# A change to a kernel

A Trainium2 kernel in raw Bass. Each change is traced through the code before it is run; then its result is given, and at the end why.

## The inputs

From the reference program:

~~~python
kernel_name = 'mk_prb_d1_jaxref_r8_9a3f7e'
_drawn_inputs = setup_inputs
def setup_inputs(seed: int=0):
    np.random.seed(seed)
    _w = jnp.asarray
    def _L0_attn_setup():
        import jax, jax.numpy as jnp
        import numpy as np
        B, S, E, H = (4, 256, 128, 16)
        D = E // H
        def _split_heads(x):
            b, s, _ = x.shape
            return x.reshape(b, s, H, D).transpose(0, 2, 1, 3)
        key = jax.random.key(seed)
        ks = jax.random.split(key, 6)
        scale = 1.0 / np.sqrt(E)
        return {'inputs': jax.random.normal(ks[0], (B, S, E), dtype=jnp.float32), 'Wq': jax.random.normal(ks[1], (E, E), dtype=jnp.float32) * scale, 'bq': jnp.zeros((E,), dtype=jnp.float32), 'Wk': jax.random.normal(ks[2], (E, E), dtype=jnp.float32) * scale, 'bk': jnp.zeros((E,), dtype=jnp.float32), 'Wv': jax.random.normal(ks[3], (E, E), dtype=jnp.float32) * scale, 'bv': jnp.zeros((E,), dtype=jnp.float32), 'Wo': jax.random.normal(ks[4], (E, E), dtype=jnp.float32) * scale, 'bo': jnp.zeros((E,), dtype=jnp.float32)}
    _L0_attn_in = _L0_attn_setup()
    def _L0_ffn_setup():
        import jax, jax.numpy as jnp
        import numpy as np
        TOP_K = 2
        key = jax.random.key(seed)
        k0, k1, k2, k3, k4 = jax.random.split(key, 5)
        B, S, D, H, E = (4, 256, 128, 256, 8)
        x = jax.random.normal(k0, (B, S, D), dtype=jnp.float32)
        router_w = jax.random.normal(k1, (E, D), dtype=jnp.float32) * D ** (-0.5)
        w_gate = jax.random.normal(k2, (E, D, H), dtype=jnp.float32) * D ** (-0.5)
        w_up = jax.random.normal(k3, (E, D, H), dtype=jnp.float32) * D ** (-0.5)
        w_down = jax.random.normal(k4, (E, H, D), dtype=jnp.float32) * H ** (-0.5)
        return {'x': x, 'router_w': router_w, 'w_gate': w_gate, 'w_up': w_up, 'w_down': w_down}
    _L0_ffn_in = _L0_ffn_setup()
    _d = {'L0_attn_inputs': _L0_attn_in['inputs'], 'L0_attn_Wq': _L0_attn_in['Wq'], 'L0_attn_bq': _L0_attn_in['bq'], 'L0_attn_Wk': _L0_attn_in['Wk'], 'L0_attn_bk': _L0_attn_in['bk'], 'L0_attn_Wv': _L0_attn_in['Wv'], 'L0_attn_bv': _L0_attn_in['bv'], 'L0_attn_Wo': _L0_attn_in['Wo'], 'L0_attn_bo': _L0_attn_in['bo'], 'L0_ffn_router_w': _L0_ffn_in['router_w'], 'L0_ffn_w_gate': _L0_ffn_in['w_gate'], 'L0_ffn_w_up': _L0_ffn_in['w_up'], 'L0_ffn_w_down': _L0_ffn_in['w_down']}
    _x0 = _d['L0_attn_inputs']
    _d['L0_attn_inputs'] = jax.random.normal(jax.random.fold_in(jax.random.key(seed), 1), (4, 1024, 128), dtype=_x0.dtype)
    del _x0
    return _d
def setup_inputs(seed=0):
    import zlib
    import numpy as np
    out = dict(_drawn_inputs(seed))
    spreads = {'L0_attn_bq': (0.0, 0.8),
     'L0_attn_bk': (0.0, 0.8),
     'L0_attn_bv': (0.0, 0.1),
     'L0_attn_bo': (0.0, 0.1)}
    factors = {}
    for name, (base, spread) in spreads.items():
        noise = np.random.default_rng([zlib.crc32(name.encode()), seed]).standard_normal(out[name].shape)
        drawn = base * np.exp(spread * noise) if base else spread * noise
        out[name] = jnp.asarray(drawn.astype(out[name].dtype))
    for name, factor in factors.items():
        out[name] = (out[name] * factor).astype(out[name].dtype)
    return out
~~~

## The kernel

This version passes the check below. Parts that the changes do not touch are left out, as marked.

~~~python
from contextlib import ExitStack
import numpy as np
import concourse.bass as bass
from concourse import mybir
F32 = mybir.dt.float32
F32R = mybir.dt.float32r
I32 = mybir.dt.int32
U32 = mybir.dt.uint32
BF16 = mybir.dt.bfloat16
ALU = mybir.AluOpType
ACT = mybir.ActivationFunctionType
AX = mybir.AxisListType
P = 128
B, S, E = 4, 1024, 128
H = 16
D = E // H
NE = 8
F = 256
T = B * S
NT = T // P
CH = 512
NC = T // CH
TPC = CH // P
KT = S // P
# ... lines 25 to 32 stand in the diff
NPB = 4
NQ = 4
XW = E + 4
SCALE = float(np.float32(1.0) / np.sqrt(np.float32(D)))
# ... lines 37 to 42 left out
TILES = 2 * NT + NE
FF0 = 28
LOADS = 16 * 8
STEPS = ((0, 0, 1, 0), (0, 1, 1, 1), (1, 0, 0, 0), (1, 1, 0, 1))
LAST_STEPS = ((0, 0, 1, 0), (0, 1, 0, 0), (1, 0, 1, 1), (1, 1, 0, 1))
def steps_of(u):
    return LAST_STEPS if u >= LAST_S else STEPS
# ... lines 50 to 55 stand in the diff
AT_AT = {KT * (PPB * b + PPB) + LV + 2: b for b in range(B)}
YO_AT = {KT * (PPB * b + PPB) + LV + 3: b for b in range(B)}
UNITS = range(-LX, U + LV + 4)
REST = range(2, NC)
# ... lines 60 to 67 left out
SUM_AT = {U - 4 + b: b for b in range(B)}
RANKS_AT = -1
MATCH_AT = {7 + i: i for i in range(12)}
# ... lines 71 to 92 stand in the diff
            x_no["ranks",] = len(x_no)
        if u == IDX_AT:
# ... lines 95 to 105 stand in the diff
        ctx.enter_context(nc.allow_non_contiguous_dma(reason="bias columns"))
        def sb(name, shape, dt=F32):
            return ctx.enter_context(nc.sbuf_tensor(name, shape, dt))
        def sem(name):
            return ctx.enter_context(nc.semaphore(name))
        def sems(name, n=2):
            return [sem(f"{name}{k}") for k in range(n)]
        def dram(name, shape, dt):
            return nc.dram_tensor(name, shape, dt).ap()
# ... lines 115 to 118 left out
        x_sb = sb("x_sb", [P, NT, XW])
        v_all = sb("v_all", [P, NT, H, VC])
        qk = [sb(f"qk{s}", [P, 2, S], F32R) for s in range(NQ)]
        probs = sb("probs", [P, NPB, 2, 2, CH])
        stage = sb("stage", [P, 3, 2, 2, CH])
        qk_st, hi_st, lo_st = (stage[:, k] for k in range(3))
        in_tiles = (stage[:, :, :, :, :].rearrange("p k s z t -> p (k s z t)").bitcast(BF16)[:, 0:2 * NT * 2 * TILES]
                    .rearrange("p (k n w t) -> p k n w t", k=2, n=NT, w=2))
        gu_w = sb("gu_w", [P, 2, 2, F])
        dn_w = sb("dn_w", [P, 2, F // P, E])
        attn = sb("attn", [P, 2, 2, TPC, E])
        y_acc = sb("y_acc", [P, NT, E])
# ... lines 131 to 145 left out
        attn_T = sb("attn_T", [P, 2 * TPC, P])
        o_sb = sb("o_sb", [P, 2, CH])
        recip = sb("recip", [P, 2, TPC, 4])
        maxima = sb("maxima", [P, 2, KT, 2])
        m_parts = sb("m_parts", [P, 2, 2, 2, KT])
        m_rows = sb("m_rows", [32, 2, P])
        xg = sb("xg", [P, 4, XW])
        xg_T = sb("xg_T", [P, 2, P])
        gate_is = sb("gate_is", [P, 2, 2])
        gate = sb("gate", [P, 4])
        gu = sb("gu", [P, 2, 2, F])
        th = sb("th", [P, 2, F])
        gxu = sb("gxu", [P, F])
        hid = sb("hid", [P, 2, F])
        result = sb("result", [P, 3, E])
        xnT = sb("xnT", [P, NC, CH])
# ... lines 162 to 165 left out
        bcol = sb("bcol", [P, 4])
# ... lines 167 to 169 left out
        ident = sb("ident", [P, P])
        rank = sb("rank", [P, NE])
        before = sb("before", [P, P], BF16)
# ... lines 173 to 181 left out
        tile_f = sb("tile_f", [P, TILES])
        tile_expert = sb("tile_expert", [P, TILES], I32)
        slot_f = sb("slot_f", [P, 2, NT])
        slot_i = sb("slot_i", [P, 2, 2, NT], I32)
# ... lines 186 to 195 stand in the diff
        x_in, proj_in, small_in, wo_in = sems("x_in", B), sem("proj_in"), sem("small_in"), sem("wo_in")
        ident_step, const_step, before_step = (sem(n) for n in ("ident_step", "const_step", "before_step"))
        zeros_ready, filled_up, pads_ready, pv_zero = (
            sem(n) for n in ("zeros_ready", "filled_up", "pads_ready", "pv_zero"))
        stat_done, mom_step, var_ready, std_ready, rstd_ready = (sem(n) for n in ("stat_done", "mom_step", "var_ready", "std_ready", "rstd_ready"))
        rw_T, rw_ready, bv_ready, bo_ps, bo_ready = (sem(n) for n in ("rw_T", "rw_ready", "bv_ready", "bo_ps", "bo_ready"))
        xn_ready, xn_rest, lg_ps, iota_ready, acc_set, added = (sem(n) for n in ("xn_ready", "xn_rest", "lg_ps", "iota_ready", "acc_set", "added"))
        lg_ready, hi_ready, lo_ready = (sem(n) for n in ("lg_ready", "hi_ready", "lo_ready"))
        parts_stored = sems("parts_stored", NC)
        chosen_ready, gexp_in, gexp_out, routed, rows_ready = (sem(n) for n in (
            "chosen_ready", "gexp_in", "gexp_out", "routed", "rows_ready"))
        rows_stored, acc_in, sum_step = sem("rows_stored"), sems("acc_in", B), sem("sum_step")
        slots_known, match_step, tiles_ready, places_ready, idx_step, idx_ready = (sem(n) for n in (
            "slots_known", "match_step", "tiles_ready", "places_ready", "idx_step", "idx_ready"))
        qk_in, s_filled, s_read, x_filled, x_read = sems("qk_in", NQ), sem("s_filled"), sem("s_read"), sem("x_filled"), sem("x_read")
        pv_done, o_out, recip_ready = sem("pv_done"), sem("o_out"), sem("recip_ready")
# ... lines 212 to 220 stand in the diff
        @block.sync
        def _(sp):
            def load_x(b):
                n = NT // B
                sp.dma_start(x_sb[:, b * n:(b + 1) * n, 0:E], x_t[:, b * n:(b + 1) * n, :]).then_inc(x_in[b], 16)
            load_x(0)
            sp.dma_start(wq[:, :], Wq).then_inc(proj_in, 16)
            sp.dma_start(wk[:, :], Wk).then_inc(proj_in, 16)
# ... lines 229 to 242 left out
            def load_pair(p):
# ... lines 244 to 246 left out
                for c in range(2 * b, 2 * b + 2):
                    sp.wait_ge(parts_stored[c], 80)
                t = slice(b * S, (b + 1) * S)
                for h in range(2) if p > 0 else (0,):
                    for a in range(2):
                        r = slice(64 * h + 16 * a, 64 * h + 16 * a + 16)
                        sp.dma_start(qk[s][r, 0, :].bitcast(F32),
                                     q_dram[h0 + h, :, :, t].rearrange("k d t -> (k d) t")).then_inc(qk_in[s], 16)
# ... lines 255 to 261 stand in the diff
            def expert_of(t):
                return nc.values_load(tile_expert[0:1, t:t + 1], engines=[mybir.EngineType.SP], min_val=0, max_val=NE - 1,
                                      skip_runtime_bounds_check_because="it counts how many of seven ends are passed")
            def load_gate_up(t):
                if t >= 2:
                    sp.wait_ge(s_filled, s_full("up", t - 2))
                e = expert_of(t)
                sp.dma_start(gu_w[:, t % 2, 0, :], w_gate[bass.ds(e, 1)].rearrange("a d f -> (a d) f")).then_inc(gu_in[t % 2], 16)
# ... lines 270 to 279 left out
            for u in UNITS:
# ... lines 281 to 300 left out
                if u - 1 in EXPERT_AT:
                    job, c = EXPERT_AT[u - 1]
# ... lines 303 to 318 left out
            sp.wait_ge(y_out, 16 * (B + 1))
        @block.gpsimd
        def _(pool):
            pool.memset(ident[:, :], 0.0).then_inc(ident_step, 1)
            pool.wait_ge(ident_step, 1)
            pool.affine_select(out=ident[:, :], in_=ident[:, :], compare_op=ALU.not_equal, fill=1.0, base=0,
                               pattern=[[-1, P]], channel_multiplier=1).then_inc(ident_step, 1)
            pool.wait_ge(ident_step, 2)
# ... lines 327 to 333 stand in the diff
            pool.wait_ge(iota_ready, 2)
# ... lines 335 to 352 left out
            def number_tiles(k):
# ... lines 354 to 358 left out
                pool.tensor_tensor(one, one, row_b[:, 0:1].rearrange("p (n a) -> p n a", a=1).broadcast_to([P, NT, TILES]),
                                   ALU.mult).then_inc(tiles_ready, 1)
# ... lines 361 to 366 stand in the diff
                pool.indirect_dma_start(out=xg[:, t % 4, :], out_offset=None, in_=rows_dram,
                                        in_offset=bass.IndirectOffsetOnAxis(ap=idx[:, t:t + 1], axis=0)).then_inc(xg_in[t % 4], 16)
# ... lines 369 to 372 left out
            def gate_of(t):
# ... lines 374 to 380 stand in the diff
                pool.wait_ge(gate_step, 2 * t + 2)
                pool.tensor_tensor(gate[:, s:s + 1], gate_is[:, 1, 0:1], gate_is[:, 1, 1:2], ALU.add).then_inc(gate_ready, 1)
# ... lines 383 to 389 stand in the diff
                if t >= 2:
                    pool.wait_ge(s_filled, s_full("rows", t))
# ... lines 392 to 405 stand in the diff
                    add_result(t - 1)
                if t + 3 < TILES:
                    fetch_rows(t + 3)
            add_result(TILES - 1)
        @block.scalar
        def _(act):
            act.dma_start(bcol[:, 0:1], bq.rearrange("(e a) -> e a", a=1)).then_inc(small_in, 16)
            act.dma_start(bcol[:, 1:2], bk.rearrange("(e a) -> e a", a=1)).then_inc(small_in, 16)
# ... lines 414 to 421 left out
            def norm(c):
                if c == REST[0]:
                    act.wait_ge(rstd_ready, 2)
                for j in range(TPC):
                    n = c * TPC + j
# ... lines 427 to 450 stand in the diff
                    if c + 1 < NC:
                        norm(c + 1)
                if job == "q":
# ... lines 454 to 476 left out
            for a in range(2):
                r = slice(64 + 16 * a, 64 + 16 * a + 16)
                act.dma_start(qk[0][r, 0, :].bitcast(F32), q_dram[1, :, :, 0:S].rearrange("k d t -> (k d) t")).then_inc(qk_in[0], 16)
                act.dma_start(qk[0][r, 1, :].bitcast(F32), k_dram[1, a:a + 2, :, 0:S].rearrange("k d t -> (k d) t")).then_inc(qk_in[0], 16)
            def gate_exp():
                act.wait_ge(gexp_in, 1)
                act.activation(gm[:, 2], gm[:, 1], ACT.Exp).then_inc(gexp_out, 1)
# ... lines 484 to 528 stand in the diff
                if job == "gate":
                    take_gate(c)
# ... lines 531 to 559 stand in the diff
                if u in EV_AT:
                    take_out(EV_AT[u])
                if u in MT_AT:
                    take_shift(MT_AT[u])
# ... lines 564 to 569 left out
        def _(dve):
# ... lines 571 to 591 left out
            def norm(c):
                for j in range(TPC):
                    n = c * TPC + j
                    dve.tensor_scalar(x_sb[:, n, 0:E], x_sb[:, n, 0:E], mom[:, 0, n:n + 1], mom[:, 1, n:n + 1],
                                      ALU.subtract, ALU.mult).then_inc(xn_ready, 1)
            def upper(c):
                s = c % 2
# ... lines 599 to 605 stand in the diff
                        dve.wait_ge(hi_ready, 2 * c + z + 1)
                        dve.tensor_tensor(lo_st[:, s, z, :], qk_st[:, s, z, :], hi_st[:, s, z, :], ALU.subtract).then_inc(lo_ready, 1)
            def statistics(b):
                dve.wait_ge(x_in[b], 16)
                for n in range(b * NT // B, (b + 1) * NT // B):
                    dve.bn_stats(stats[:, n, :], x_sb[:, n, 0:E]).then_inc(stat_done, 1)
            statistics(0)
            dve.wait_ge(stat_done, NT // B)
# ... lines 614 to 648 left out
            def route(part):
# ... lines 650 to 652 left out
                last = slot_map[:, 0, :, NT - 1:NT].rearrange("p e n -> p (e n)")
# ... lines 654 to 716 left out
            def match_tiles(i):
# ... lines 718 to 722 left out
                dve.tensor_tensor(in_tiles[:, k, n, 1, :], iota_b[:, 0:TILES].rearrange("p (a t) -> p a t", a=1).broadcast_to([P, 16, TILES]),
                                  tile_of[:, k, n].rearrange("p (n a) -> p n a", a=1).broadcast_to([P, 16, TILES]),
                                  ALU.is_equal).then_inc(match_step, 1)
# ... lines 726 to 732 stand in the diff
                                  ALU.is_equal).then_inc(places_ready, 1)
            def take_idx():
                i = X_NO["idx",]
# ... lines 736 to 739 left out
                dve.scalar_tensor_tensor(idx_f, two[:, 0, :], float(P), idx_f, ALU.mult, ALU.add).then_inc(x_read, 1)
# ... lines 741 to 758 left out
            def divide(p):
# ... lines 760 to 762 left out
                dve.reciprocal(recip[:, s], o[:, :, :, D:D + 1].rearrange("p n j a -> p n (j a)")).then_inc(recip_ready, 1)
                dve.wait_ge(recip_ready, p + 1)
                if hp == 0 and b >= 2:
                    dve.wait_ge(s_filled, s_full("at", b - 2, 1))
                for q in range(2):
                    ins = dve.tensor_tensor(attn[:, b % 2, q, :, 16 * hp:16 * hp + 16].rearrange("p n (h d) -> p n h d", d=D),
                                            o[:, :, q:4:2, 0:D],
                                            recip[:, s, :, q:4:2].rearrange("p n (h a) -> p n h a", a=1)
# ... lines 771 to 781 stand in the diff
                dve.wait_ge(acc_in[b], 16)
                if b == 0:
                    dve.wait_ge(bo_ready, 1)
                dve.tensor_tensor(x_sb[:, n, 0:E], x_sb[:, n, 0:E],
# ... lines 786 to 792 stand in the diff
                    for h in range(2):
                        reduce(u + LX, h)
                    if (u + LX) % KT == KT - 1:
# ... lines 796 to 819 left out
        def _(pe):
# ... lines 821 to 854 stand in the diff
                mm.then_inc(lg_ps, 1)
            def chunk_job(job, c):
                if job == "turn":
# ... lines 858 to 886 left out
            def fill(i):
                if i == 1:
                    pe.wait_ge(lg_ready, 1)
                for _ in range(FILL):
                    mm = pe.matmul(ps[:, 7, CH - P:CH], ident[:, :], ident[:, :], start=True, stop=True)
                if i == len(FILL_AT) - 1:
                    mm.then_inc(filled_up, 1)
            def ranks():
                pe.wait_ge(chosen_ready, 1)
                pe.wait_ge(before_step, 2)
                bank = x_room(X_NO["ranks",])
# ... lines 898 to 900 left out
            def slot_rows():
                bank = x_room(X_NO["idx",])
                pe.wait_ge(places_ready, 8)
                pe.wait_ge(tiles_ready, 4)
                for k in range(2):
                    for n in range(NT):
                        mm = pe.matmul(ps[:, bank, 0:2 * TILES], at_places[:, k, n, :], in_tiles[:, k, n, :, :].rearrange("p w t -> p (w t)"),
                                       start=(k == 0 and n == 0), stop=(k == 1 and n == NT - 1))
                mm.then_inc(x_filled, 1)
            def x_room(i):
# ... lines 911 to 914 left out
                elif i >= 2:
                    pe.wait_ge(x_read, i - 1)
# ... lines 917 to 933 stand in the diff
                mm = pe.matmul(ps[:, x_bank(i) + k, :], t[r, 0, qt * P:(qt + 1) * P], t[r, 1, k * CH:(k + 1) * CH],
                               start=True, stop=True)
                if k == 1:
# ... lines 937 to 943 stand in the diff
                    else:
                        pe.wait_ge(o_out, p)
                n, h0 = (p // PPB) * KT + kt, 2 * (p % PPB)
                for h in range(2):
                    for q in range(2):
                        j = 2 * h + q
                        mm = pe.matmul(ps[32 * j:32 * j + VC, 7, :], v_all[:, n, h0 + h, :], probs[:, v % NPB, q, h, :],
                                       start=(kt == 0), stop=(kt == KT - 1))
# ... lines 952 to 958 stand in the diff
                bank = x_room(X_NO["out", p])
# ... lines 960 to 1001 stand in the diff
            for u in UNITS:
                for n, (mh, k, sh, q) in enumerate(steps_of(u)):
                    for job in CHUNK_AT.get((u, n), ()):
# ... lines 1005 to 1016 stand in the diff
                    turn_shift(MT_AT[u])
# ... lines 1018 to 1030 left out
def kernel(**inputs):
# ... lines 1032 to 1035 left out
    for name in _INS:
        a = np.ascontiguousarray(inputs[name])
        arrays[name] = a
        args.append(nc.dram_tensor(name, a.shape, mybir.dt.from_np(a.dtype), kind="ExternalInput").ap())
# ... lines 1040 to 1042 left out
~~~

## The check

Each version is built for the chip and then run in the instruction-level simulator with its race detector on. The run must end, and the outputs must be finite and agree with the reference within bounds. A version can fail by a data race, a semaphore race, a deadlock, NaN or inf, wrong values, a read of memory that it has not written, or a refusal by the build. The simulator fills memory that was never written with NaN and refuses most reads of bytes that still belong to an earlier tile.

## Change 1, to the kernel above

~~~diff
--- before.py
+++ after.py
@@ -25,8 +25,7 @@
 NP = B * H // 2
 PPB = H // 2
 U = NP * KT
-ROWS_M = 34
-ROWS_S = 36
+ROWS = 64
 VC = D + 1
 LX = 11
 LV = 2
@@ -50,6 +49,7 @@
 EXPERT_AT = {FF0 + 3 * c: ("rows", c) for c in range(TILES + 2)}
 for _t in range(TILES):
     EXPERT_AT[FF0 + 3 * _t + 1], EXPERT_AT[FF0 + 3 * _t + 2] = ("gate", _t), ("up", _t)
+HALF_NO = {EXPERT_AT[u]: n for n, u in enumerate(sorted(EXPERT_AT))}
 MT_AT = {KT * p + KT - LX: p for p in range(NP)}
 EV_AT = {KT * p + KT - 1 + LV: p for p in range(NP)}
 OT_AT = {KT * p + KT + LV: p for p in range(NP)}
@@ -71,22 +71,33 @@
 IDX_AT = 24
 LAST_S = U - LX
 def numbers():
-    s_no, x_no = {}, {}
+    opened, filled, read, x_no = [], [], [], {}
+    def plain(job):
+        for order in (opened, filled, read):
+            order.append(job)
     for job in (("turn", 0), ("turn", 1), ("q", 0), ("k", 0), ("v", 0), ("q", 1), ("k", 1), ("v", 1)):
-        s_no[job] = len(s_no)
+        plain(job)
     for u in UNITS:
-        for n, (mh, _, sh, q) in enumerate(steps_of(u)):
+        for n in range(4):
             for job in CHUNK_AT.get((u, n), ()):
                 if job[0] != "lg":
-                    s_no[job] = len(s_no)
-            if n == 2 and u in EXPERT_AT:
-                s_no[EXPERT_AT[u]] = len(s_no)
-            if 0 <= u < U:
-                s_no["score", u, sh, q] = len(s_no)
+                    plain(job)
+            mh, _, sh, q = steps_of(u)[n]
+            scores = [("score", u, sh, q)] if 0 <= u < U else []
+            piece = [EXPERT_AT[u]] if u in EXPERT_AT else []
+            read.extend(scores)
+            if u < LAST_S:
+                opened.extend((piece if n == 2 else []) + scores)
+                filled.extend((piece if n == 3 else []) + scores)
+            else:
+                opened.extend(scores + (piece if n == 2 else []))
+                filled.extend(scores + (piece if n == 3 else []))
             if 0 <= u + LX < U and ("max", u + LX, mh) not in x_no:
                 x_no["max", u + LX, mh] = len(x_no)
+        if u in EXPERT_AT:
+            read.append(EXPERT_AT[u])
         if u in MT_AT:
-            s_no["shift", MT_AT[u]] = len(s_no)
+            plain(("shift", MT_AT[u]))
         if u in OT_AT:
             x_no["out", OT_AT[u]] = len(x_no)
         if u == RANKS_AT:
@@ -95,11 +106,21 @@
             x_no["idx",] = len(x_no)
         for a in range(2):
             if u in AT_AT:
-                s_no["at", AT_AT[u], a] = len(s_no)
+                plain(("at", AT_AT[u], a))
             if u in YO_AT:
-                s_no["yo", YO_AT[u], a] = len(s_no)
-    return s_no, x_no
-S_NO, X_NO = numbers()
+                plain(("yo", YO_AT[u], a))
+    read_no = {job: n for n, job in enumerate(read)}
+    last = {bank: (bank - 3, None) for bank in range(3)}
+    bank_of, freed_by = {}, {}
+    for job in opened:
+        if job == ("score", LAST_S, LAST_STEPS[0][2], LAST_STEPS[0][3]):
+            newest = max(when for when, _ in last.values())
+            last.update({bank: (newest + bank / 8, "maxima") for bank in (4, 5, 6)})
+        bank_of[job] = min(last, key=lambda bank: last[bank][0])
+        freed_by[job] = last[bank_of[job]][1]
+        last[bank_of[job]] = (read_no[job], job)
+    return {job: n for n, job in enumerate(filled)}, read_no, bank_of, freed_by, x_no
+FILL_NO, READ_NO, BANK_OF, FREED_BY, X_NO = numbers()
 def build(nc, x, Wq, bq, Wk, bk, Wv, bv, Wo, bo, router_w, w_gate, w_up, w_down, out):
     ctx = ExitStack()
     with ctx:
@@ -186,10 +207,6 @@
         ps = ctx.enter_context(nc.psum_tensor("ps", [P, 8, CH], F32))
         x_t = x.rearrange("b (m p) e -> p (b m) e", p=P)
         out_t = out.rearrange("b (m p) e -> p (b m) e", p=P)
-        first_wide = S_NO["score", LAST_S, LAST_STEPS[0][2], LAST_STEPS[0][3]]
-        wide = [first_wide % 3, (first_wide + 1) % 3, (first_wide + 2) % 3, 4, 5, 6]
-        def s_bank(j):
-            return j % 3 if j < first_wide else wide[(j - first_wide) % 6]
         def x_bank(i):
             return 3 + 2 * (i % 2) if i <= last_max else 3
         last_max = X_NO["max", U - 1, 1]
@@ -212,9 +229,11 @@
         m_step, m_split, m_in = sem("m_step"), sem("m_split"), sems("m_in")
         gu_in, dn_in, xg_in = sems("gu_in"), sems("dn_in"), sems("xg_in", 4)
         gate_step, gate_ready, hid_step, hid_ready = (sem(n) for n in ("gate_step", "gate_ready", "hid_step", "hid_ready"))
-        y_ready, last_ready, y_out = sem("y_ready"), sem("last_ready"), sem("y_out")
+        y_ready, last_ready, y_out, half_done = sem("y_ready"), sem("last_ready"), sem("y_out"), sem("half_done")
         def s_full(*job):
-            return S_NO[job] + 1
+            return FILL_NO[job] + 1
+        def s_taken(*job):
+            return READ_NO[job] + 1
         def x_full(*job):
             return X_NO[job] + 1
         block = ctx.enter_context(nc.Block())
@@ -255,7 +274,7 @@
                         sp.dma_start(qk[s][r, 1, :].bitcast(F32),
                                      k_dram[h0 + h, a:a + 2, :, t].rearrange("k d t -> (k d) t")).then_inc(qk_in[s], 16)
             def shift_rows(p):
-                sp.wait_ge(s_read, s_full("shift", p))
+                sp.wait_ge(s_read, s_taken("shift", p))
                 for h in range(2):
                     sp.dma_start(qk[p % NQ][64 * h + 34:64 * h + 36, 0, :].bitcast(F32),
                                  m_rows[16 * h:16 * h + 16, p % 2, :]).then_inc(m_in[p % 2], 16)
@@ -327,7 +346,7 @@
             for s in range(NQ):
                 for h in range(2):
                     for z in range(2):
-                        pool.memset(qk[s][64 * h + 32:64 * h + 36, z, :].bitcast(F32), float(z)).then_inc(pads_ready, 1)
+                        pool.memset(qk[s][64 * h + 32:64 * h + 64, z, :].bitcast(F32), float(z)).then_inc(pads_ready, 1)
                         pool.wait_ge(pads_ready, 4 * s + 2 * h + z + 1)
             pool.iota(iota_i[:, :], [[1, P]], base=0, channel_multiplier=0).then_inc(iota_ready, 1)
             pool.iota(row_i[:, :], [[0, 1]], base=0, channel_multiplier=1).then_inc(iota_ready, 1)
@@ -361,6 +380,13 @@
                 pool.wait_ge(tiles_ready, 2 * k + 2)
             for k in range(2):
                 number_tiles(k)
+            def clear_shift(p):
+                pool.wait_ge(s_filled, s_full("score", KT * (p - NQ) + KT - 1, 0, 1))
+                for h in range(2):
+                    pool.memset(qk[p % NQ][64 * h + 32:64 * h + 36, 0, :].bitcast(F32), 0.0).then_inc(pads_ready, 1)
+                    pool.wait_ge(pads_ready, 4 * NQ + 2 * (p - NQ) + h + 1)
+            clear_shift(NQ)
+            clear_shift(NQ + 1)
             def fetch_rows(t):
                 if t >= 4:
                     pool.wait_ge(s_filled, s_full("rows", t - 4))
@@ -374,7 +400,7 @@
                 s = t % 4
                 pool.wait_ge(xg_in[s], 16 * (t // 4 + 1))
                 if t >= 4:
-                    pool.wait_ge(s_read, s_full("rows", t - 2))
+                    pool.wait_ge(s_read, s_taken("rows", t - 2))
                 pool.tensor_scalar(gate_is[:, 0, :], xg[:, s, E:E + 2], tile_f[:, t:t + 1], None, ALU.is_equal).then_inc(gate_step, 1)
                 pool.wait_ge(gate_step, 2 * t + 1)
                 pool.tensor_tensor(gate_is[:, 1, :], gate_is[:, 0, :], xg[:, s, E + 2:E + 4], ALU.mult).then_inc(gate_step, 1)
@@ -383,7 +409,7 @@
                 pool.wait_ge(gate_ready, t + 1)
             def hidden(t):
                 s = t % 2
-                pool.wait_ge(s_read, s_full("up", t))
+                pool.wait_ge(s_read, s_taken("up", t))
                 pool.tensor_tensor(gxu[:, :], gu[:, s, 0, :], gu[:, s, 1, :], ALU.mult).then_inc(hid_step, 1)
                 pool.tensor_scalar(th[:, s, :], th[:, s, :], 1.0, 0.5, ALU.add, ALU.mult).then_inc(hid_step, 1)
                 pool.wait_ge(hid_step, 2 * t + 2)
@@ -392,14 +418,18 @@
                 pool.tensor_tensor(hid[:, s, :], gxu[:, :], th[:, s, :], ALU.mult).then_inc(hid_ready, 1)
                 pool.wait_ge(hid_ready, t + 1)
             def add_result(t):
-                pool.wait_ge(s_read, s_full("rows", t + 2))
+                pool.wait_ge(s_read, s_taken("rows", t + 2))
                 if t == 0:
                     pool.wait_ge(acc_set, 32)
                 else:
                     pool.wait_ge(added, 16 * t)
                 pool.indirect_dma_start(out=acc_dram, out_offset=bass.IndirectOffsetOnAxis(ap=idx[:, t:t + 1], axis=0),
                                         in_=result[:, t % 3, :], in_offset=None, compute_op=ALU.add).then_inc(added, 16)
+            cleared = NQ + 2
             for t in range(TILES):
+                if cleared < NP and KT * (cleared - NQ + 1) <= FF0 + 3 * t - 1:
+                    clear_shift(cleared)
+                    cleared += 1
                 gate_of(t)
                 hidden(t)
                 if t >= 1:
@@ -427,24 +457,24 @@
                     act.activation(x_sb[:, n, 0:E], x_sb[:, n, 0:E], ACT.Identity, scale=mom[:, 1, n:n + 1],
                                    bias=mom[:, 5, n:n + 1]).then_inc(xn_rest, 1)
             def take_turn(c):
-                j = S_NO["turn", c]
-                act.wait_ge(s_filled, j + 1)
-                act.activation(xnT[:, c, :], ps[:, s_bank(j), :], ACT.Copy).then_inc(s_read, 1)
+                job = ("turn", c)
+                act.wait_ge(s_filled, s_full(*job))
+                act.activation(xnT[:, c, :], ps[:, BANK_OF[job], :], ACT.Copy).then_inc(s_read, 1)
             def take_q(c):
-                j = S_NO["q", c]
+                job = ("q", c)
                 if c >= 2:
                     act.wait_ge(lo_ready, 2 * c - 2)
-                act.wait_ge(s_filled, j + 1)
-                act.activation(qk_st[:, c % 2, 0, :], ps[:, s_bank(j), :], ACT.Identity, bias=bcol[:, 3:4], scale=SCALE).then_inc(s_read, 1)
+                act.wait_ge(s_filled, s_full(*job))
+                act.activation(qk_st[:, c % 2, 0, :], ps[:, BANK_OF[job], :], ACT.Identity, bias=bcol[:, 3:4], scale=SCALE).then_inc(s_read, 1)
             def take_k(c):
-                j = S_NO["k", c]
-                act.wait_ge(s_filled, j + 1)
-                act.activation(qk_st[:, c % 2, 1, :], ps[:, s_bank(j), :], ACT.Identity, bias=bcol[:, 1:2]).then_inc(s_read, 1)
+                job = ("k", c)
+                act.wait_ge(s_filled, s_full(*job))
+                act.activation(qk_st[:, c % 2, 1, :], ps[:, BANK_OF[job], :], ACT.Identity, bias=bcol[:, 1:2]).then_inc(s_read, 1)
             def take_v(c):
-                j = S_NO["v", c]
-                act.wait_ge(s_filled, j + 1)
+                job = ("v", c)
+                act.wait_ge(s_filled, s_full(*job))
                 act.activation(v_all[:, c * TPC:(c + 1) * TPC, :, 0:D],
-                               ps[:, s_bank(j), :].rearrange("p (n h d) -> p n h d", h=H, d=D), ACT.Copy).then_inc(s_read, 1)
+                               ps[:, BANK_OF[job], :].rearrange("p (n h d) -> p n h d", h=H, d=D), ACT.Copy).then_inc(s_read, 1)
             def take_chunk_job(job, c):
                 if job == "turn":
                     take_turn(c)
@@ -484,45 +514,45 @@
             def weights(u, h, q):
                 if u >= NPB:
                     act.wait_ge(pv_done, u - NPB + 1)
-                j = S_NO["score", u, h, q]
-                act.wait_ge(s_filled, j + 1)
-                act.activation(probs[:, u % NPB, q, h, :], ps[:, s_bank(j), :], ACT.Exp).then_inc(s_read, 1)
+                job = ("score", u, h, q)
+                act.wait_ge(s_filled, s_full(*job))
+                act.activation(probs[:, u % NPB, q, h, :], ps[:, BANK_OF[job], :], ACT.Exp).then_inc(s_read, 1)
             def take_out(p):
                 act.wait_ge(pv_done, KT * p + KT)
                 if p >= 2:
                     act.wait_ge(x_filled, x_full("out", p - 2))
                 act.activation(o_sb[:, p % 2, :], ps[:, 7, :], ACT.Copy).then_inc(o_out, 1)
             def take_shift(p):
-                j = S_NO["shift", p]
-                act.wait_ge(s_filled, j + 1)
+                job = ("shift", p)
+                act.wait_ge(s_filled, s_full(*job))
                 if p >= 2:
                     act.wait_ge(m_in[p % 2], 32 * (p // 2))
-                act.activation(m_rows[:, p % 2, :], ps[0:32, s_bank(j), 0:P], ACT.Copy).then_inc(s_read, 1)
+                act.activation(m_rows[:, p % 2, :], ps[0:32, BANK_OF[job], 0:P], ACT.Copy).then_inc(s_read, 1)
             def take_rows(c):
-                j = S_NO["rows", c]
-                act.wait_ge(s_filled, j + 1)
+                job = ("rows", c)
+                act.wait_ge(s_filled, s_full(*job))
                 if c < TILES:
                     if c >= 2:
                         act.wait_ge(s_filled, s_full("up", c - 2))
-                    ins = act.activation(xg_T[:, c % 2, :], ps[:, s_bank(j), 0:P], ACT.Copy)
+                    ins = act.activation(xg_T[:, c % 2, :], ps[:, BANK_OF[job], 0:P], ACT.Copy)
                 if c >= 2:
                     t = c - 2
                     act.wait_ge(gate_ready, t + 1)
                     if t >= 3:
                         act.wait_ge(added, 16 * (t - 2))
-                    ins = act.activation(result[:, t % 3, :], ps[:, s_bank(j), P:P + E], ACT.Copy, scale=gate[:, t % 4:t % 4 + 1])
+                    ins = act.activation(result[:, t % 3, :], ps[:, BANK_OF[job], P:P + E], ACT.Copy, scale=gate[:, t % 4:t % 4 + 1])
                 ins.then_inc(s_read, 1)
             def take_gate(t):
-                j, s = S_NO["gate", t], t % 2
-                act.wait_ge(s_filled, j + 1)
+                job, s = ("gate", t), t % 2
+                act.wait_ge(s_filled, s_full(*job))
                 if t >= 2:
                     act.wait_ge(hid_ready, t - 1)
-                act.activation(th[:, s, :], ps[:, s_bank(j), 0:F], ACT.Tanh, scale=0.5)
-                act.activation(gu[:, s, 0, :], ps[:, s_bank(j), 0:F], ACT.Copy).then_inc(s_read, 1)
+                act.activation(th[:, s, :], ps[:, BANK_OF[job], 0:F], ACT.Tanh, scale=0.5)
+                act.activation(gu[:, s, 0, :], ps[:, BANK_OF[job], 0:F], ACT.Copy).then_inc(s_read, 1)
             def take_up(t):
-                j = S_NO["up", t]
-                act.wait_ge(s_filled, j + 1)
-                act.activation(gu[:, t % 2, 1, :], ps[:, s_bank(j), 0:F], ACT.Copy).then_inc(s_read, 1)
+                job = ("up", t)
+                act.wait_ge(s_filled, s_full(*job))
+                act.activation(gu[:, t % 2, 1, :], ps[:, BANK_OF[job], 0:F], ACT.Copy).then_inc(s_read, 1)
             def take_expert(job, c):
                 if job == "rows":
                     take_rows(c)
@@ -531,29 +561,29 @@
                 if job == "up":
                     take_up(c)
             def take_attn(b, a):
-                j = S_NO["at", b, a]
-                act.wait_ge(s_filled, j + 1)
+                job = ("at", b, a)
+                act.wait_ge(s_filled, s_full(*job))
                 if b >= 1:
                     act.wait_ge(s_filled, s_full("yo", b - 1, a))
-                act.activation(attn_T[:, a * TPC:(a + 1) * TPC, :].rearrange("p n q -> p (n q)"), ps[:, s_bank(j), :], ACT.Copy).then_inc(s_read, 1)
+                act.activation(attn_T[:, a * TPC:(a + 1) * TPC, :].rearrange("p n q -> p (n q)"), ps[:, BANK_OF[job], :], ACT.Copy).then_inc(s_read, 1)
             def take_proj(b, a):
-                j, n = S_NO["yo", b, a], (2 * b + a) * TPC
+                job, n = ("yo", b, a), (2 * b + a) * TPC
                 if b == 0 and a == 0:
                     act.wait_ge(rows_ready, 4)
                     act.wait_ge(rows_stored, 32)
                     act.wait_ge(idx_ready, 1)
-                act.wait_ge(s_filled, j + 1)
-                act.activation(y_acc[:, n:n + TPC, :].rearrange("p n q -> p (n q)"), ps[:, s_bank(j), :], ACT.Copy).then_inc(s_read, 1)
+                act.wait_ge(s_filled, s_full(*job))
+                act.activation(y_acc[:, n:n + TPC, :].rearrange("p n q -> p (n q)"), ps[:, BANK_OF[job], :], ACT.Copy).then_inc(s_read, 1)
             for u in UNITS:
                 if u == RANKS_AT:
                     gate_exp()
                 for n, (_, _, h, q) in enumerate(steps_of(u)):
                     for job in CHUNK_AT.get((u, n), ()):
                         take_chunk_job(*job)
-                    if n == 2 and u in EXPERT_AT:
-                        take_expert(*EXPERT_AT[u])
                     if 0 <= u < U:
                         weights(u, h, q)
+                if u in EXPERT_AT:
+                    take_expert(*EXPERT_AT[u])
                 if u == LOGITS_AT:
                     act.wait_ge(lg_ps, NC)
                     act.activation(lg[:, :, :].rearrange("p n e -> p (n e)"), ps[:, 7, 0:NT * NE], ACT.Copy).then_inc(lg_ready, 1)
@@ -599,7 +629,7 @@
                 if c >= 2:
                     dve.wait_ge(parts_stored[c - 2], 80)
                 for z in range(2):
-                    dve.wait_ge(s_read, s_full("qk"[z], c))
+                    dve.wait_ge(s_read, s_taken("qk"[z], c))
                     dve.tensor_scalar(hi_st[:, s, z, :].bitcast(I32), qk_st[:, s, z, :].bitcast(I32), TOP, None,
                                       ALU.bitwise_and).then_inc(hi_ready, 1)
                     if c < 2:
@@ -726,7 +756,7 @@
             def match_places(i):
                 k, n = i // 4, slice(8 * (i % 4), 8 * (i % 4) + 8)
                 if i == 0:
-                    dve.wait_ge(s_read, s_full("v", NC - 1))
+                    dve.wait_ge(s_read, s_taken("v", NC - 1))
                     dve.wait_ge(lg_ready, 1)
                 dve.tensor_tensor(at_places[:, k, n, :], iota_b[:, :].rearrange("p (a r) -> p a r", a=1).broadcast_to([P, 8, P]),
                                   place_of[:, k, n].rearrange("p (n a) -> p n a", a=1).broadcast_to([P, 8, P]),
@@ -771,11 +801,11 @@
                                             .broadcast_to([P, TPC, 2, D]), ALU.mult)
                 ins.then_inc(x_read, 1)
             def last_sum(a):
-                j, n = S_NO["yo", B - 1, a], (2 * (B - 1) + a) * TPC
-                dve.wait_ge(s_filled, j + 1)
+                job, n = ("yo", B - 1, a), (2 * (B - 1) + a) * TPC
+                dve.wait_ge(s_filled, s_full(*job))
                 if a == 0:
                     dve.wait_ge(sum_step, B)
-                dve.tensor_tensor(y_acc[:, n:n + TPC, :], x_sb[:, n:n + TPC, 0:E], ps[:, s_bank(j), :].rearrange("p (n e) -> p n e", e=E),
+                dve.tensor_tensor(y_acc[:, n:n + TPC, :], x_sb[:, n:n + TPC, 0:E], ps[:, BANK_OF[job], :].rearrange("p (n e) -> p n e", e=E),
                                   ALU.add).then_inc(last_ready, 1)
             def sum_batch(b):
                 n = slice(b * NT // B, (b + 1) * NT // B)
@@ -786,7 +816,7 @@
                                   bo_row[:, :].rearrange("p (a e) -> p a e", a=1).broadcast_to([P, NT // B, E]), ALU.add).then_inc(sum_step, 1)
                 if b < B - 1:
                     dve.wait_ge(sum_step, b + 1)
-                    dve.wait_ge(s_read, s_full("yo", b, 1))
+                    dve.wait_ge(s_read, s_taken("yo", b, 1))
                     dve.tensor_tensor(y_acc[:, n, :], y_acc[:, n, :], x_sb[:, n, 0:E], ALU.add).then_inc(y_ready, 1)
             for u in UNITS:
                 if 0 <= u + LX < U:
@@ -821,34 +851,33 @@
             pe.wait_ge(ident_step, 2)
             for _ in range(WARM):
                 pe.matmul(ps[:, 6, 0:P], ident[:, :], ident[:, :], start=True, stop=True)
-            def s_room(j):
-                if j >= first_wide + 6:
-                    pe.wait_ge(s_read, j - 5)
-                elif j >= first_wide + 3:
+            def s_room(*job):
+                before_it = FREED_BY[job]
+                if before_it == "maxima":
                     pe.wait_ge(x_read, last_max + 1)
-                elif j >= 3:
-                    pe.wait_ge(s_read, j - 2)
-                return s_bank(j)
+                elif before_it is not None:
+                    pe.wait_ge(s_read, s_taken(*before_it))
+                return BANK_OF[job]
             def turn_norm(c):
                 if c < 2:
                     pe.wait_ge(xn_ready, (c + 1) * TPC)
                 else:
                     pe.wait_ge(xn_rest, (c - 1) * TPC)
-                bank = s_room(S_NO["turn", c])
+                bank = s_room("turn", c)
                 for j in range(TPC):
                     mm = pe.transpose(ps[:, bank, j * P:(j + 1) * P], x_sb[:, c * TPC + j, 0:E], ident[:, :])
                 mm.then_inc(s_filled, 1)
             def project(job, c, weights):
-                pe.wait_ge(s_read, s_full("turn", c))
-                bank = s_room(S_NO[job, c])
+                pe.wait_ge(s_read, s_taken("turn", c))
+                bank = s_room(job, c)
                 pe.matmul(ps[:, bank, :], weights[:, :], xnT[:, c, :], start=True, stop=True).then_inc(s_filled, 1)
             def project_v(c):
-                bank = s_room(S_NO["v", c])
+                bank = s_room("v", c)
                 for j in range(TPC):
                     mm = pe.matmul(ps[:, bank, j * E:(j + 1) * E], xnT[:, c, j * P:(j + 1) * P], wv[:, :], start=True, stop=True)
                 mm.then_inc(s_filled, 1)
             def logits(c):
-                pe.wait_ge(s_read, s_full("turn", c))
+                pe.wait_ge(s_read, s_taken("turn", c))
                 for n in range(c * TPC, (c + 1) * TPC):
                     mm = pe.matmul(ps[:, 7, n * NE:(n + 1) * NE], xnT[:, c, (n - c * TPC) * P:(n - c * TPC + 1) * P], rw_cols[:, :],
                                    start=True, stop=True)
@@ -917,17 +946,18 @@
                 return x_bank(i)
             def score(u, h, q):
                 p, kt = u // KT, u % KT
-                t, r = qk[p % NQ], slice(64 * h, 64 * h + ROWS_S)
+                t, r = qk[p % NQ], slice(64 * h, 64 * h + ROWS)
                 if kt == 0 and (h, q) == steps_of(u)[0][2:]:
                     pe.wait_ge(m_in[p % 2], 32 * (p // 2 + 1))
-                bank = s_room(S_NO["score", u, h, q])
+                bank = s_room("score", u, h, q)
                 pe.matmul(ps[:, bank, :], t[r, 1, kt * P:(kt + 1) * P], t[r, 0, q * CH:(q + 1) * CH],
                           start=True, stop=True).then_inc(s_filled, 1)
             def find_max(x, h, k):
                 p, qt = x // KT, x % KT
-                t, r = qk[p % NQ], slice(64 * h, 64 * h + ROWS_M)
+                t, r = qk[p % NQ], slice(64 * h, 64 * h + ROWS)
                 if qt == 0 and h == 0 and k == 0:
                     pe.wait_ge(qk_in[p % NQ], LOADS * (p // NQ + 1))
+                    pe.wait_ge(pads_ready, 4 * NQ + 2 * max(p - NQ + 1, 0))
                 i = X_NO["max", x, h]
                 if k == 0:
                     x_room(i)
@@ -937,7 +967,7 @@
                     mm.then_inc(x_filled, 1)
             def weigh(v):
                 p, kt = v // KT, v % KT
-                pe.wait_ge(s_read, s_full("score", v, 0, 1))
+                pe.wait_ge(s_read, s_taken("score", v, 0, 1))
                 if kt == 0:
                     if p == 0:
                         pe.wait_ge(pv_zero, 1)
@@ -952,7 +982,7 @@
                 mm.then_inc(pv_done, 1)
             def turn_shift(p):
                 pe.wait_ge(m_split, p + 1)
-                bank = s_room(S_NO["shift", p])
+                bank = s_room("shift", p)
                 pe.transpose(ps[0:32, bank, 0:P], m_parts[:, p % 2].rearrange("p h k t -> p (h k t)"), ident[:, :]).then_inc(s_filled, 1)
             def turn_out(p):
                 pe.wait_ge(o_out, p + 1)
@@ -960,42 +990,45 @@
                 for n in range(TPC):
                     mm = pe.transpose(ps[:, bank, n * P:(n + 1) * P], o_sb[:, p % 2, n * P:(n + 1) * P], ident[:, :])
                 mm.then_inc(x_filled, 1)
-            def down_and_rows(c):
-                bank = s_room(S_NO["rows", c])
-                if c >= 2:
-                    t, s = c - 2, c % 2
-                    pe.wait_ge(dn_in[s], 16 * (t // 2 + 1))
-                    pe.wait_ge(hid_ready, t + 1)
+            def expert_half(job, c, h):
+                r = slice(64 * h, 64 * h + 64)
+                if h == 0:
+                    bank = s_room(job, c)
+                else:
+                    bank = BANK_OF[job, c]
+                    pe.wait_ge(half_done, HALF_NO[job, c] + 1)
+                if job == "rows":
+                    if c >= 2:
+                        t, s = c - 2, c % 2
+                        if h == 0:
+                            pe.wait_ge(dn_in[s], 16 * (t // 2 + 1))
+                            pe.wait_ge(hid_ready, t + 1)
+                        for f in range(F // P):
+                            mm = pe.matmul(ps[:, bank, P:P + E], hid[r, s, f * P:(f + 1) * P], dn_w[r, s, f, :],
+                                           start=(h == 0 and f == 0), stop=(h == 1 and f == F // P - 1 and c >= TILES))
+                    if c < TILES:
+                        if h == 0:
+                            pe.wait_ge(xg_in[c % 4], 16 * (c // 4 + 1))
+                        mm = pe.matmul(ps[:, bank, 64 * h:64 * h + 64], xg[r, c % 4, 0:E], ident[r, r],
+                                       start=(h == 0 and c < 2), stop=(h == 1))
+                else:
+                    s, a = c % 2, ("gate", "up").index(job)
+                    if h == 0:
+                        pe.wait_ge(gu_in[s], 32 * (c // 2 + 1))
+                        pe.wait_ge(s_read, s_taken("rows", c))
                     for f in range(F // P):
-                        mm = pe.matmul(ps[:, bank, P:P + E], hid[:, s, f * P:(f + 1) * P], dn_w[:, s, f, :],
-                                       start=(f == 0), stop=(f == F // P - 1))
-                if c < TILES:
-                    pe.wait_ge(xg_in[c % 4], 16 * (c // 4 + 1))
-                    mm = pe.transpose(ps[:, bank, 0:P], xg[:, c % 4, 0:E], ident[:, :])
-                mm.then_inc(s_filled, 1)
-            def half_hidden(job, t):
-                s, a = t % 2, ("gate", "up").index(job)
-                pe.wait_ge(gu_in[s], 32 * (t // 2 + 1))
-                pe.wait_ge(s_read, s_full("rows", t))
-                bank = s_room(S_NO[job, t])
-                for f in range(F // P):
-                    mm = pe.matmul(ps[:, bank, f * P:(f + 1) * P], gu_w[:, s, a, f * P:(f + 1) * P], xg_T[:, s, :],
-                                   start=True, stop=True)
-                mm.then_inc(s_filled, 1)
-            def expert(job, c):
-                if job == "rows":
-                    down_and_rows(c)
-                else:
-                    half_hidden(job, c)
+                        mm = pe.matmul(ps[:, bank, f * P:(f + 1) * P], gu_w[r, s, a, f * P:(f + 1) * P], xg_T[r, s, :],
+                                       start=(h == 0 and f == 0), stop=(h == 1 and f == F // P - 1))
+                mm.then_inc(half_done if h == 0 else s_filled, 1)
             def turn_attn(b, a):
                 pe.wait_ge(x_read, x_full("out", PPB * b + PPB - 1))
-                bank = s_room(S_NO["at", b, a])
+                bank = s_room("at", b, a)
                 for n in range(TPC):
                     mm = pe.transpose(ps[:, bank, n * P:(n + 1) * P], attn[:, b % 2, a, n, :], ident[:, :])
                 mm.then_inc(s_filled, 1)
             def project_attn(b, a):
-                pe.wait_ge(s_read, s_full("at", b, a))
-                bank = s_room(S_NO["yo", b, a])
+                pe.wait_ge(s_read, s_taken("at", b, a))
+                bank = s_room("yo", b, a)
                 for n in range(TPC):
                     mm = pe.matmul(ps[:, bank, n * E:(n + 1) * E], attn_T[:, a * TPC + n, :], wo[:, :], start=True, stop=True)
                 mm.then_inc(s_filled, 1)
@@ -1005,12 +1038,27 @@
                         chunk_job(*job)
                     if (u, n) in FILL_AT:
                         fill(FILL_AT.index((u, n)))
-                    if n == 2 and u in EXPERT_AT:
-                        expert(*EXPERT_AT[u])
-                    if 0 <= u + LX < U:
-                        find_max(u + LX, mh, k)
-                    if 0 <= u < U:
-                        score(u, sh, q)
+                    if u in EXPERT_AT and n == 2:
+                        if u < LAST_S:
+                            find_max(u + LX, mh, k)
+                            expert_half(*EXPERT_AT[u], 0)
+                            find_max(u + LX, *steps_of(u)[3][0:2])
+                            score(u, sh, q)
+                        else:
+                            score(u, sh, q)
+                            expert_half(*EXPERT_AT[u], 0)
+                    elif u in EXPERT_AT and n == 3:
+                        if u < LAST_S:
+                            expert_half(*EXPERT_AT[u], 1)
+                            score(u, sh, q)
+                        else:
+                            score(u, sh, q)
+                            expert_half(*EXPERT_AT[u], 1)
+                    else:
+                        if 0 <= u + LX < U:
+                            find_max(u + LX, mh, k)
+                        if 0 <= u < U:
+                            score(u, sh, q)
                 if 0 <= u - LV < U:
                     weigh(u - LV)
                 if u in MT_AT:
~~~

### Trace

1. Hunks in order.
   - `ROWS = 64` replaces 34 and 36.
   - `HALF_NO` numbers the expert pieces by unit.
   - `numbers()` now yields separate orders for opening, filling and reading PSUM banks 0-2 (later also 4-6), plus `BANK_OF` and `FREED_BY`. `s_bank` goes, while `half_done` and `s_taken` are new.
   - Waits on `s_read` move to `s_taken`.
   - The initial pad memset covers rows 32:64 of each half of `qk`.
   - `clear_shift(p)` on Pool zeroes rows 32:36 of `qk[p % 4]`, z=0, and increments `pads_ready`.
   - ACT takes the expert piece at the end of a unit.
   - `s_room` takes a job. `find_max` waits on `pads_ready`.
   - `expert_half` splits each expert job into two 64-row matmul sets, and the PE step order changes.

2. Constants: KT=8, NP=32, U=256, TILES=72, LX=11, LAST_S=245. Expert units run from 28 to 247: rows 72 at 244, rows 73 at 247, and up 71 at 28+213+2=243. In the branch `u < LAST_S`, u+LX is at most 255, so the unguarded `find_max` calls are in range. All expert units lie below U, so the unguarded `score` exists.

3. Does `s_filled` rise in the order of `filled`?
   - For u<245, PE at n=2 runs max(1,0), half 0 (increments `half_done`), max(1,1), score. At n=3 it runs half 1 (`s_filled`), then score. The list has the score at n=2, then piece and score at n=3: equal.
   - For u=247 it is score, half 0, score, half 1; the list appends scores, then the piece at n=3: equal.
   - `shift`, `at` and `yo` follow in all three lists.

4. Does `s_read` rise in the order of `read`? ACT takes the chunk jobs and `weights` per n, then `take_expert` after the loop, then `take_shift`. The list appends the piece after the n loop and before the shift. Equal. The last two `yo` jobs are read by DVE without an `s_read` increment, but they are the final entries and nothing opens after them except each other. With six banks, `yo` 3,1 takes an older one.

5. Banks, by hand. After a unit with a piece, let A hold s2, B hold s3, C hold the piece.
   - Next unit: s0→A, s1→B, piece→C (the old piece was read before the new s0). The new piece has a read number above s0 and s1, so s2→A (waits for s0) and s3→B (waits for s1). No score enters C while the two halves are open.
   - With a shift at the end of the unit: shift→A (s2), next s0→B, s1→C (old piece), piece→A (shift), s2→B, s3→C. Still disjoint, and every awaited read belongs to a job already filled.
   - At `("score", 245, 1, 0)`, banks 4-6 enter at newest+0.5 to +0.75 with "maxima", closed by `pe.wait_ge(x_read, last_max + 1)`. Initial banks have -3, -2, -1 and no wait.

6. Can ACT and PE now lock? PE at gate's half 0 waits for `s_taken("rows", c)`, which ACT gives at the end of the previous unit. To get there ACT needs the fills of that unit, already issued by PE, and `pv_done` of u-3. `take_rows(c)` needs `gate_ready` c-1, which depends on Pool; step 9 looks at Pool.

7. Two row tiles write one PSUM bank. The Trainium skill's PSUM page says two TensorE writes from different row tiles of one tiling mode in one bank and quadrant collide. Half 1 runs after `pe.wait_ge(half_done, HALF_NO[job, c] + 1)`, and `half_done` is attached to half 0's last matmul. The first piece, unit 28, is number 0 and waits for 1; the n-th waits for n+1, one increment per piece. Matmuls complete in program order, so half 0 has landed. The previous piece's half 1 in that bank was read by ACT before `s_room` passes. Neighbouring scores and maxima use other banks.

8. Flags and values.
   - Gate: h=0,f=0 has start and clears the bank's bits; f=1 finds them clear and overwrites; h=1 adds to both column ranges. The sum over 128 partitions is complete.
   - Rows, c=0: h=0 starts and writes columns 0:64; h=1 without start writes 64:128, whose bits are clear. out[e,j]=xg[64h+j,e], the transpose.
   - Rows, c=2: the down matmul f=0,h=0 starts, f=1 adds, then columns 0:64 overwrite. Half 1 adds twice in P:P+E and overwrites 64:128.
   - c=72: down only, and `mm` is still bound.
   - Only the last matmul into the bank carries stop. The skill says `last_mm` has no observable effect, so unstopped columns hold right sums.
   - Operands: `xg[r]` with `ident[r, r]` both start at partition 0 or 64, F32, N=64. `hid[r]`/`dn_w[r]` and `gu_w[r]`/`xg_T[r]` match as well. Legal.

9. Rows 32:64 in the scores and maxima.
   - Rows 36:64 hold 0 in z=0 and 1 in z=1, product 0. `load_pair` writes rows 0:32 only, and `shift_rows` rows 34:36.
   - The maxima now also read rows 34:36, which for pair 4 hold pair 0's shift unless cleared. `find_max` waits for 16+2·max(p-3,0): 16 for p=0..3, 18 for p=4, 72 for p=31. `clear_shift(p)` ends at 16+2(p-4)+2: 18 for p=4, 72 for p=31. Equal.
   - Memset against older reads: it waits for the fill of score (8(p-4)+7, 0, 1), the last score of that pair in both step tables. Earlier scores and maxima of pair p-4 are complete by PE order. The old shift DMA is ordered through `m_in` before the first of those scores.
   - Memset against the new shift DMA: `find_max` of p waits for the clear, and maxima, `turn_shift`, `s_read` and DMA follow.

10. Does Pool clear in time? Clears 4 and 5 wait for units 7 and 15; they are needed at units 21 and 29. `number_tiles` comes first with waits that are partly left out; the printed match jobs lie at units 7 to 18, so nothing printed puts it beyond 21.
    - In the loop, t=0: 24<=27 clears 6, waiting for unit 23. t=1: 32<=30 fails. t=2: 32<=33 clears 7, needed at 45.
    - General: Pool reaches trip t after rows(t), unit 28+3t, at most 8p-21, against need at 8p-11.
    - Last: p=31 needs 224<=27+3t, so t=66, unit 226 against 237. Trips reach 71. One clear per trip suffices, since a clear is due only every 8 units.
    - The awaited unit is at most 26+3t, already passed, so `gate_of` is not delayed into a cycle.

11. Overwrites behind split pieces. `xg_T` and `gu_w` wait for `s_full("up", ...)`, `hid` for `s_full("rows", t)`, `xg` for rows t-4. Each such increment sits on half 1, after half 0 is done. `hidden` and `add_result` wait on `s_taken`, hence on ACT's actual reads. The moved `find_max` k=1 needs no `x_room`; its bank pair was taken at k=0.

12. Left-out lines might still use an old name or pair `s_read` with `s_full`; that cannot be seen and is not assumed. No fault was found in the printed lines. The riskiest new access is half 1 into the bank opened by half 0, closed by the `half_done` wait; next is the maxima's read of rows 34:36, closed by the `pads_ready` wait. The forecast is a pass.

Verdict before the run: it passes the check (chance of passing: 86 in 100).

### Result

The version passed the check. It also gave the right result on a Trainium2 chip.

## Why change 1 passed

A near version failed with a data race:

~~~text
PsumBankConflict: PSUM bank conflict (core 0): PE WRITE(ps) and the earlier PE WRITE(ps) both use PSUM bank 0, partitions 0-31, and nothing orders them: the earlier instruction is PE instruction #646 and engine PE is only synchronized with PE instructions through #642. PSUM collision: two Tensor Engine matmuls from different row tiles (stationary operands at SBUF partitions 0 and 64, tiling mode 64x128) write the same PSUM bank quadrant (partitions 0-127 and 0-127) without ordering. The PE array runs different row tiles of one tiling mode concurrently; on trn2 this is NRT error 1004 (PSUM_COLLISION) at 4 or more fp32 columns per matmul and silently wrong sums at 1-2 columns.
[cut]
~~~

From that version to this one (the hunks that bear on the fault; one other is left out):

~~~diff
--- before.py
+++ after.py
@@ -50,4 +50,5 @@
 for _t in range(TILES):
     EXPERT_AT[FF0 + 3 * _t + 1], EXPERT_AT[FF0 + 3 * _t + 2] = ("gate", _t), ("up", _t)
+HALF_NO = {EXPERT_AT[u]: n for n, u in enumerate(sorted(EXPERT_AT))}
 MT_AT = {KT * p + KT - LX: p for p in range(NP)}
 EV_AT = {KT * p + KT - 1 + LV: p for p in range(NP)}
@@ -229,5 +230,5 @@
         gu_in, dn_in, xg_in = sems("gu_in"), sems("dn_in"), sems("xg_in", 4)
         gate_step, gate_ready, hid_step, hid_ready = (sem(n) for n in ("gate_step", "gate_ready", "hid_step", "hid_ready"))
-        y_ready, last_ready, y_out = sem("y_ready"), sem("last_ready"), sem("y_out")
+        y_ready, last_ready, y_out, half_done = sem("y_ready"), sem("last_ready"), sem("y_out"), sem("half_done")
         def s_full(*job):
             return FILL_NO[job] + 1
@@ -992,5 +993,9 @@
             def expert_half(job, c, h):
                 r = slice(64 * h, 64 * h + 64)
-                bank = s_room(job, c) if h == 0 else BANK_OF[job, c]
+                if h == 0:
+                    bank = s_room(job, c)
+                else:
+                    bank = BANK_OF[job, c]
+                    pe.wait_ge(half_done, HALF_NO[job, c] + 1)
                 if job == "rows":
                     if c >= 2:
@@ -1013,7 +1019,6 @@
                     for f in range(F // P):
                         mm = pe.matmul(ps[:, bank, f * P:(f + 1) * P], gu_w[r, s, a, f * P:(f + 1) * P], xg_T[r, s, :],
-                                       start=(h == 0), stop=(h == 1))
-                if h == 1:
-                    mm.then_inc(s_filled, 1)
+                                       start=(h == 0 and f == 0), stop=(h == 1 and f == F // P - 1))
+                mm.then_inc(half_done if h == 0 else s_filled, 1)
             def turn_attn(b, a):
                 pe.wait_ge(x_read, x_full("out", PPB * b + PPB - 1))
~~~

The easiest place to break is the second half of each expert piece. `expert_half` puts half 0 (`r` = 0:64) and half 1 (64:128) into one bank. The Trainium skill's PSUM page says different row tiles may not access one bank at the same time, and that software must keep them apart. Program order on PE is not enough.

In the near version half 1 only took `BANK_OF[job, c]`, and half 0 incremented nothing. The message names two PE writes to bank 0 from stationary operands at partitions 0 and 64, with PE synchronized only through #642 while the earlier write is #646. It names no job; an expert piece is likely, since those lines differ. Here `mm.then_inc(half_done if h == 0 else s_filled, 1)` marks half 0's last matmul, and `pe.wait_ge(half_done, HALF_NO[job, c] + 1)` precedes half 1. The pieces are numbered from 0 in unit order, with one increment each, so wait n+1 needs exactly piece n's half 0.

The near version's `start=(h == 0)` would also let f=1 clear the bits of f=0's columns, so half 1 would overwrite there. By the skill's zero-region rule that gives wrong sums without an error on the chip (not run). `start=(h == 0 and f == 0)` avoids it.

The trace in hindsight. The forecast was right. Step 7 decided it: it named the row-tile collision and the `half_done` wait, and step 8 closed the flags. Step 10's "Pool reaches trip t after rows(t)" holds only from t=2, since the first `add_result` runs in trip 1: trip 0 waits for no expert piece, and trip 1 follows `hidden(0)`, which waits for up 0 of unit 30. Both come earlier than stated, so its margin stands. Step 6 sends the Pool question to step 9, but step 10 carries most of it. Recounted: 220 expert units from 28 to 247 less the two gaps 245 and 246 give 218 pieces; clear p=31 falls on trip 66, after unit 226, against unit 237. Step 4's DVE-only reading of the last `yo` jobs and step 10's `number_tiles` timing rest partly on left-out lines, as does step 12's doubt about old names. The simulator pass settles these for the build and the simulator, and the reported chip run shows the right result there.

To carry over. When a matmul contraction is split over two row tiles of one tiling mode that accumulate in one PSUM bank, check for a completion wait or an explicit drain between the halves, and that only the first matmul of the bank's group carries `start`.
